# A change to a kernel

A Trainium2 kernel in raw Bass. Each change is traced through the code before it is run; then its result is given, and at the end why.

## The inputs

From the reference program:

~~~python
kernel_name = 'mk_xattn_ffn_d4_seqx_r8_631e70'
~~~

The reference program's inputs, by name, type and shape:

~~~text
x: float32 [64, 64, 128]
ctx_1024: float32 [64, 64, 128]
mask_Bx1xSxS2_ff0: float32 [64, 1, 64, 64]
L0_xattn_wq: float32 [128, 128]
L0_xattn_bq: float32 [128]
L0_xattn_wk: float32 [128, 128]
L0_xattn_bk: float32 [128]
L0_xattn_wv: float32 [128, 128]
L0_xattn_bv: float32 [128]
L0_xattn_wo: float32 [128, 128]
L0_xattn_bo: float32 [128]
L0_xattn_time_decay: float32 []
L0_ffn_router_w: float32 [8, 128]
L0_ffn_w1: float32 [8, 128, 512]
L0_ffn_w2: float32 [8, 512, 128]
L1_ffn_gate_w: float32 [8, 128]
L1_ffn_gate_b: float32 [8]
L1_ffn_W1: float32 [8, 128, 512]
L1_ffn_b1: float32 [8, 512]
L1_ffn_W2: float32 [8, 512, 128]
L1_ffn_b2: float32 [8, 128]
L2_xattn_wq: float32 [128, 16, 8]
L2_xattn_wk: float32 [128, 16, 8]
L2_xattn_wv: float32 [128, 16, 8]
L2_xattn_wo: float32 [16, 8, 128]
L2_ffn_weight: float32 [128, 128]
L2_ffn_bias: float32 [128]
L3_xattn_W_qa: float32 [8, 128, 128]
L3_xattn_b_qa: float32 [8, 128]
L3_xattn_W_ka: float32 [8, 128, 128]
L3_xattn_b_ka: float32 [8, 128]
L3_xattn_W_va: float32 [8, 128, 128]
L3_xattn_b_va: float32 [8, 128]
L3_xattn_W_qt: float32 [8, 128, 128]
L3_xattn_b_qt: float32 [8, 128]
L3_xattn_W_kt: float32 [8, 128, 128]
L3_xattn_b_kt: float32 [8, 128]
L3_xattn_W_vt: float32 [8, 128, 128]
L3_xattn_b_vt: float32 [8, 128]
L3_xattn_W_o: float32 [8, 128, 128]
L3_xattn_b_o: float32 [8, 128]
L3_xattn_W_ffn: float32 [8, 128, 128]
L3_xattn_b_ffn: float32 [8, 128]
L3_xattn_gamma: float32 [8, 128]
L3_xattn_beta: float32 [8, 128]
L3_xattn_gating_factor: float32 [8]
L3_ffn_scale: float32 [128]
L3_ffn_centroids: float32 [8, 128]
L3_ffn_up_w: float32 [8, 128, 512]
L3_ffn_down_w: float32 [8, 256, 128]
~~~

## The kernel

This version passes the check below. Parts that the changes do not touch are left out, as marked.

~~~python
from contextlib import ExitStack
import concourse.bass as bass
from concourse import mybir
ALU = mybir.AluOpType
ACT = mybir.ActivationFunctionType
F32 = mybir.dt.float32
AX_X = mybir.AxisListType.X
NT = 32
NBK = 8
NEG = -1000000000.0
MAGIC = 12582912.0
SQ = ["L0q", "L0k", "L0v", "L0o", "L2q", "L2k", "L2v", "L2o", "qa", "qar", "ka", "kar", "qt", "qtr", "kt", "ktr",
      "va", "vt", "o3", "ffn3"]
COL = ["bq0", "bk0", "qa", "qar", "ka", "kar", "qt", "qtr", "kt", "ktr", "gamma", "beta", "gf", "td"]
ROW = ["bv0", "bo0", "bv3", "bo3", "bffn3", "b2ffn", "scale3"]
SM = ["r0", "r1", "c3", "gb", "revi", "nh"]
CST = {"ident": 128, "ones": 128, "tri": 128, "cos": 128, "sin": 128, "dist": 64, "causal": 64, "km8": 4, "km16": 2, "jm": 4, "DS": 128, "DG": 1, "e0": 16, "e1": 16, "chunk": 40}
# ... lines 18 to 23 left out
class Plan:
    def __init__(self, nc, ctx):
        self.nc = nc
        self.ctx = ctx
        self.q = {n: Queue(n) for n in ("pe", "act", "dve", "pool", "sp")}
        self.at = {}
    def phase(self, name):
        for n, q in self.q.items():
            if n != "sp":
                q.sem = self.ctx.enter_context(self.nc.semaphore(f"{name}_{n}"))
                q.count = 0
    def dma_sem(self, name):
        return self.ctx.enter_context(self.nc.semaphore(name))
# ... lines 37 to 45 left out
    def dma(self, f, out, in_, sem, m, n, w=()):
        self.at[m] = (sem, 16 * n)
        self.q["sp"].ops.append((f, (out, in_), {}, tuple(w), (sem, 16)))
# ... lines 49 to 61 left out
def build(nc, x, ctx_in, mask, wsq, cols, rows, smalls, consts, wq2, w1a, w2a, w1b, w2b, b1, b2, upw, dnw, out):
    with ExitStack() as es:
        def sb(name, shape, dt=F32):
            return es.enter_context(nc.sbuf_tensor(name, shape, dt))
        def psum(name, n):
            return es.enter_context(nc.psum_tensor(name, [128, n], F32))
        P = Plan(nc, es)
        V, S, G, T = nc.vector, nc.scalar, nc.gpsimd, nc.tensor
        def pe(f, *a, **k):
            P.op("pe", f, *a, **k)
        def act(f, *a, **k):
            P.op("act", f, *a, **k)
        def dve(f, *a, **k):
            P.op("dve", f, *a, **k)
        before = []
        def pool(f, *a, w=(), m=None, **k):
            key = m or f"pool.{len(before)}"
            P.op("pool", f, *a, w=tuple(w) + tuple(before[-1:]), m=key, **k)
            before.append(key)
# ... lines 81 to 89 left out
        X = sb("X", [128, NT, 128])
        CT = sb("CT", [128, NT * 128])
        W = sb("W", [128, len(SQ), 128])
        C = sb("C", [128, len(COL)])
        R = sb("R", [128, len(ROW), 128])
        M = sb("M", [128, len(SM), 8])
        K = {n: sb("k_" + n, [128, c]) for n, c in CST.items()}
        big1 = sb("big1", [128, 4096])
        big2 = sb("big2", [128, 4096])
# ... lines 99 to 101 left out
        ratio = sb("ratio", [128, 4])
        km16t = sb("km16t", [128, 2])
        ny = sb("ny", [128, 8])
        csq = sb("csq", [128, 8])
        wdT = sb("wdT", [128, 128])
# ... lines 107 to 112 stand in the diff
        uni = sb("uni", [128, 12288])
        Qx = sb("Qx", [128, 2048])
        bqm = sb("bqm", [128, 4])
        jm2 = sb("jm2", [128, 4])
        Kx = [uni[:, 512 + 512 * i:1024 + 512 * i] for i in range(2)]
        sS = [uni[:, 1536 + 1024 * i:2560 + 1024 * i] for i in range(2)]
        PT = [uni[:, 3584 + 1024 * i:4608 + 1024 * i] for i in range(2)]
# ... lines 120 to 132 left out
        qv = [uni[:, 8192 + 512 * i:8704 + 512 * i] for i in range(6)]
        rt = [[sb(f"rt{i}_{j}", [128, 64]) for j in range(14)] for i in range(2)]
# ... lines 135 to 141 left out
        for L, n in (("F0", 11), ("F1", 5)):
# ... lines 143 to 145 left out
        idxS = sb("idxS", [128, NT, 2], mybir.dt.uint32)
        idxG = sb("idxG", [128, NT, 2], mybir.dt.uint32)
        mvb = [sb(f"mvb{i}", [128, 16]) for i in range(8)]
        gb = [sb(f"gb{i}", [128, 128]) for i in range(8)]
        gates = sb("gates", [128, NT, 2])
# ... lines 151 to 155 left out
        b7 = psum("b7", 512)
        HB = [b2p[:, :], bS[:, 0:512], bS[:, 512:1024], b7[:, :]]
        YB = [bP[:, 0:512], bP[:, 512:1024]]
        ident, ones, tri = K["ident"], K["ones"], K["tri"]
        def w_(n):
            i = SQ.index(n)
            return W[:, i, :]
        def col(n):
            i = COL.index(n)
            return C[:, i:i + 1]
        def row(n):
# ... lines 167 to 189 stand in the diff
            for n, q in P.q.items():
                if n != "sp" and q.sem is not None and q.count:
                    key = f"end.{n}.{name}"
                    P.at[key] = (q.sem, q.count)
                    lasts.append(key)
# ... lines 195 to 198 left out
        def layernorm(k, src, dst, r, w=(), free=()):
            statistics(k, src, r, w, free)
            normalise(k, src, dst, r)
        def statistics(k, src, r, w=(), free=()):
            dve(V.bn_stats, stt_[r][:, :], src, w=tuple(w) + tuple(free), m=f"{k}.st")
            dve(V.bn_aggr, mv[r][:, :], stt_[r][:, :], w=[f"{k}.st"], m=f"{k}.ag")
            dve(V.tensor_scalar, ve[r][:, :], mv[r][:, 1:2], 1e-5, None, ALU.add, w=[f"{k}.ag"], m=f"{k}.ve")
            pool(G.tensor_tensor, rs[r][:, :], ve[r][:, :], sm("nh")[:, 0:1], ALU.pow, w=[f"{k}.ve"], m=f"{k}.rs")
# ... lines 207 to 212 stand in the diff
                return t.rearrange("p (n k) -> p n k", k=32)
            def steps(it):
                k, src, dst, n, am, bufs, w = it
                nb = n // 32
                a, b_, c, d, e = (q[:, 0:n] for q in bufs)
                wide_ = [128, nb, 32]
                return [
                    (0, V.tensor_reduce, (am[:, 0:nb], blk(src), AX_X, ALU.max), {"apply_absolute_value": True}),
                    (0, V.tensor_scalar, (am[:, 0:nb], am[:, 0:nb], 1.0 / 7.5, 1e-30, ALU.mult, ALU.max), {}),
                    (0, V.reciprocal, (am[:, 32:32 + nb], am[:, 0:nb]), {}),
                    (G.tensor_tensor, V.tensor_tensor,
                     (blk(a), blk(src), am[:, 32:32 + nb].unsqueeze(2).to_broadcast(wide_), ALU.mult), {}),
                    (0, V.scalar_tensor_tensor, (b_, a, -1.0, a, ALU.mult, ALU.max), {}),
                    (0, V.tensor_scalar, (c, b_, 2.0, -4.0, ALU.is_ge, ALU.mult), {}),
                    (0, V.tensor_scalar, (d, b_, 4.0, -2.0, ALU.is_ge, ALU.mult), {}),
                    (0, V.scalar_tensor_tensor, (b_, c, 8.0, d, ALU.add, ALU.add), {}),
                    (0, V.tensor_tensor, (a, a, b_, ALU.mult), {}),
                    (0, V.tensor_scalar, (b_, a, MAGIC, MAGIC, ALU.add, ALU.subtract), {}),
                    (0, V.tensor_tensor, (e, b_, a, ALU.subtract), {}),
                    (0, V.scalar_tensor_tensor, (a, e, 0.5, b_, ALU.is_equal, ALU.subtract), {}),
                    (0, V.tensor_scalar, (c, c, 0.03125, -0.125, ALU.mult, ALU.add), {}),
                    (0, V.scalar_tensor_tensor, (b_, d, 0.125, c, ALU.mult, ALU.add), {}),
                    (0, V.tensor_tensor, (a, a, b_, ALU.mult), {}),
                    (G.tensor_tensor, V.tensor_tensor,
                     (blk(dst), blk(a), am[:, 0:nb].unsqueeze(2).to_broadcast(wide_), ALU.mult), {})]
            for n, row_ in enumerate(zip(*[steps(it) for it in items])):
                for i, (g, v, a, kw) in enumerate(row_):
                    key = f"{items[i][0]}.q{n}"
                    if g and split:
                        pool(g, *a, w=last[i], m=key, **kw)
                    else:
                        dve(v, *a, w=last[i], m=key, **kw)
                    last[i] = (key,)
            return [k[0] for k in last]
        begin("su")
        su = link("dve", "su.v", first=["ld.const"])
        su(V.tensor_scalar, dec[:, :], K["dist"][:, :], col("td"), -1.0, ALU.mult, ALU.mult)
        su(V.tensor_scalar, bqm[:, :], K["jm"][:, :], col("bq0"), None, ALU.mult)
        su(V.tensor_scalar, jm2[:, :], K["jm"][:, :], 8 ** -0.5, None, ALU.mult)
        su(V.tensor_tensor, csq[:, :], sm("c3"), sm("c3"), ALU.mult, m="su.csq")
        act(S.activation, ratio[:, 0:1], col("gf"), ACT.Exp, scale=-1.0, w=["ld.const"], m="su.e")
# ... lines 254 to 264 stand in the diff
            P.dma(nc.sync.dma_start, SP[L][0][0:1024 * n, :].rearrange("(p r c) d -> p r (c d)", p=128, c=8),
                  zero[:, :].unsqueeze(1).to_broadcast([128, n, 1024]), zs, "zeroed", 5, w=["su.zero"])
            P.dma(nc.sync.dma_start, SP[L][1][1024 * n:1024 * n + 128, :], zero[:, 0:128], zs, "zeroed", 5, w=["su.zero"])
        P.dma(nc.sync.dma_start, SP["F3"][0].rearrange("(p r) d -> p r d", p=128),
              zero[:, 0:128].unsqueeze(1).to_broadcast([128, 39, 128]), zs, "zeroed", 5, w=["su.zero"])
# ... lines 270 to 280 stand in the diff
            for e in range(8 if L else 0):
                s1 = P.dma_sem(f"ld_{L}_{e}")
                P.dma(nc.sync.dma_start, W1[:, e, :], w1[e], s1, f"{L}.w{e}", 2)
                P.dma(nc.sync.dma_start, W2[:, e], w2[e].rearrange("(c p) d -> p c d", p=128), s1, f"{L}.w{e}", 2)
            return W1, W2
        def attention(L, kind, pending=None):
# ... lines 287 to 291 left out
            two = kind == 3
            vv = [v.rearrange("p (c b h d) -> p c b h d", c=8, b=2, h=2) if not two else
                  v[:, 0:272].rearrange("p (h b d) -> p h b d", h=8, b=2) for v in Vb]
            for i in range(4):
                if two:
                    pool(G.memset, Vb[i][:, 0:272], 1.0, m=f"{L}.vi{i}")
                else:
                    pool(G.memset, Vb[i], 0.0, m=f"{L}.vz{i}")
                    pool(G.memset, vv[i][0:64, :, :, 0, 8:9], 1.0, w=[f"{L}.vz{i}"], m=f"{L}.vy{i}")
                    pool(G.memset, vv[i][64:128, :, :, 1, 8:9], 1.0, w=[f"{L}.vy{i}"], m=f"{L}.vi{i}")
            if kind == 2:
                ldm = P.dma_sem("ldm")
                P.dma(nc.sync.dma_start, big2[:, 0:2048].rearrange("p (t k) -> p t k", t=NT), mv_, ldm, "ld.mask", 1)
            if kind == 1:
                ldw = P.dma_sem("ldw1")
                P.dma(nc.sync.dma_start, B1[:, :, :], b1, ldw, "ld.b", 2)
                P.dma(nc.sync.dma_start, b2r[:, :, :], b2.unsqueeze(0).to_broadcast([128, 8, 128]), ldw, "ld.b", 2)
            def if_(t, key, back=0):
                return [f"{L}.{key}{t - back}"] if t - back >= 0 else []
            def LN(t):
                w = []
# ... lines 313 to 319 stand in the diff
            def LNb(t):
                normalise(f"{L}.ln{t}", X[:, t, :], xn[t % 6][:, :], t % 4,
                          free=if_(t, "T", 6) + (if_(t, "yb", 6) if kind == 3 else []))
            def TR(t):
                pe(T.transpose, b0[:, 0:128], xn[t % 6][:, :], ident[:, :],
                   w=[f"{L}.ln{t}.xn"] + if_(t, "Tc", 1) + (if_(t, "OTc", 5) if kind != 1 else []), m=f"{L}.T{t}")
                if kind == 1:
                    for j in range(4):
                        act(S.activation, Qx[:, 512 * (t % 4) + 128 * j:512 * (t % 4) + 128 * j + 128], b0[:, 0:128], ACT.Copy,
                            scale=K["jm"][:, j:j + 1], w=[f"{L}.T{t}"] + if_(t, "SC", 4), m=f"{L}.Tc{t}" if j == 3 else None)
                    return
                act(S.activation, xnT[t % 4][:, :], b0[:, 0:128], ACT.Copy,
                    w=[f"{L}.T{t}"] + if_(t, {0: "QK", 2: "QK", 3: "Q"}[kind], 4), m=f"{L}.Tc{t}")
            def PJ(t):
                ct = CT[:, 128 * t:128 * t + 128]
                xt = xnT[t % 4][:, :]
                if kind in (0, 2):
                    n = f"L{kind}"
                    pe(T.matmul, b1p[:, 0:128], w_(n + "k"), ct, start=True, stop=True, w=if_(t, "QTc", 1))
                    pe(T.matmul, b1p[:, 128:256], w_(n + "q"), xt, start=True, stop=True, w=[f"{L}.Tc{t}"], m=f"{L}.QK{t}")
                elif kind == 3:
                    for i, (a, b) in enumerate((("ka", ct), ("kar", ct), ("kt", ct), ("ktr", ct))):
                        pe(T.matmul, b1p[:, 128 * i:128 * i + 128], w_(a), b, start=True, stop=True,
                           w=if_(t, "rq", 1), m=f"{L}.K{t}" if i == 3 else None)
                km = K["km8"][:, :].unsqueeze(2).to_broadcast([128, 4, 128])
                kx = Kx[t % 2].rearrange("p (i k) -> p i k", i=4)
                fr = if_(t, "SC", 2)
                if kind in (0, 2):
                    kin = b1p[:, 0:128].unsqueeze(1).to_broadcast([128, 4, 128])
                    if kind == 0:
                        dve(V.scalar_tensor_tensor, kx, kin, col("bk0"), km, ALU.add, ALU.mult,
                            w=[f"{L}.QK{t}"] + fr, m=f"{L}.Kx{t}")
                    else:
                        dve(V.tensor_tensor, kx, kin, km, ALU.mult, w=[f"{L}.QK{t}"] + fr, m=f"{L}.Kx{t}")
                    for j in range(4):
                        o = Qx[:, 512 * (t % 2) + 128 * j:512 * (t % 2) + 128 * j + 128]
                        act(S.activation, o, b1p[:, 128:256], ACT.Identity,
# ... lines 357 to 364 stand in the diff
                        names = (("ka", "kar", "kt", "ktr"), ("qa", "qar", "qt", "qtr"))[half]
                        base = 512 * half
                        for i, n in enumerate(names):
                            tb = K["cos"] if i % 2 == 0 else K["sin"]
                            dve(V.scalar_tensor_tensor, A[:, base + 128 * i:base + 128 * i + 128],
# ... lines 370 to 372 left out
                        a4 = A[:, base:base + 512].rearrange("p (s r n) -> p s r n", s=2, r=2)
                        if half == 0:
                            kt_ = U[t % 2][:, 0:256].rearrange("p (s n) -> p s n", s=2)
                            pool(G.tensor_tensor, kt_, a4[:, :, 0, :], a4[:, :, 1, :], ALU.add,
                                 w=[f"{L}.rk{t}"], m=f"{L}.ks{t}")
                            kk = Kx[t % 2].rearrange("p (s i k) -> p s i k", s=2, i=2)
                            for s in range(2):
                                mk = (K["km16"], km16t)[s][:, :].unsqueeze(2).to_broadcast([128, 2, 128])
                                pool(G.tensor_tensor, kk[:, s], kt_[:, s, :].unsqueeze(1).to_broadcast([128, 2, 128]), mk,
                                     ALU.mult, w=[f"{L}.ks{t}"] + fr, m=f"{L}.Kx{t}" if s == 1 else None)
            def PV(t):
                ct = CT[:, 128 * t:128 * t + 128]
                wv = {0: "L0v", 2: "L2v"}
                for b in range(2):
                    for h in range(2):
                        rhs = ident[:, :] if kind == 1 else w_(wv[kind]) if kind != 3 else w_(("va", "vt")[h])
                        pe(T.matmul, b2p[64 * h:64 * h + 64, 128 * b:128 * b + 128], ct[:, 64 * b:64 * b + 64], rhs,
                           start=True, stop=True, w=if_(t, "Vc", 1) + (if_(t, "xr", 5) if kind != 1 else []) + (if_(t, "zb", 6) if two else []),
# ... lines 391 to 399 left out
                else:
                    for h in range(2):
# ... lines 402 to 404 left out
                        if kind == 0:
                            rb = row("bv0").rearrange("p (c h d) -> p c h d", c=8, h=2)[hp, :, h, :]
                            dve(V.tensor_tensor, vb[hp, :, :, h, 0:8], pv[hp, :, :, h, :],
                                rb.unsqueeze(2).to_broadcast([64, 8, 2, 8]), ALU.add, w=wt, m=mk)
                        else:
                            act(S.activation, vb[hp, :, :, h, 0:8], pv[hp, :, :, h, :], ACT.Copy, w=wt, m=mk)
# ... lines 411 to 417 left out
            def PR(t):
                if not two:
                    return
                fr = if_(t, "SC", 2)
                A = ab[0]
# ... lines 423 to 431 left out
                for j in range(4):
                    act(S.activation, qx[:, :, j, :], qs_.rearrange("p (s n) -> p s n", s=2), ACT.Copy,
                        scale=K["jm"][:, j:j + 1], w=[f"{L}.qs{t}"] + fr, m=f"{L}.QTc{t}" if j == 3 else None)
            def SC(t):
# ... lines 436 to 438 left out
                for j in range(4):
                    for b in range(2):
# ... lines 441 to 448 left out
                        else:
                            kx = Kx[t % 2].rearrange("p (i k) -> p i k", i=4)
                            pe(T.matmul, bS[tk, 256 * j:256 * j + 256].rearrange("p (i k) -> p i k", i=4),
                               q[:, 0, j, tk], kx[:, :, tk], start=True, stop=True, w=wt, m=mk)
                nh = 8 if two else 16
                s_ = sS[t % 2]
# ... lines 455 to 457 left out
                mb = m_.unsqueeze(2).to_broadcast([128, nh, 1024 // nh])
                fr = if_(t, "PT", 2)
# ... lines 460 to 466 left out
                    dve(V.tensor_reduce, m_, s3, AX_X, ALU.max, w=[f"{L}.Se{t}"] + if_(t, "sb", 2), m=f"{L}.mx{t}")
# ... lines 468 to 478 left out
            def MX(t):
                if kind != 1:
                    return
                s_ = sS[t % 2]
# ... lines 483 to 486 left out
                dve(V.tensor_reduce, m_, s3, AX_X, ALU.max, w=[f"{L}.ad{t}"] + if_(t, "sb", 2), m=f"{L}.mx{t}")
# ... lines 488 to 558 left out
            def Z(t):
                if kind != 3:
                    return
                pe(T.matmul, b2p[:, 0:128], QTz[t % 2], w_("ffn3"), start=True, stop=True,
                   w=[f"{L}.Nc{t}", f"{L}.Vc{min(t + 5, NT - 1)}", f"{L}.xr{t}"] + if_(t, "zb", 1), m=f"{L}.Z{t}")
                dve(V.tensor_tensor, ty[t % 2], b2p[:, 0:128], row("bffn3"), ALU.add, w=[f"{L}.Z{t}"], m=f"{L}.zb{t}")
                dve(V.scalar_tensor_tensor, X[:, t, :], ty[t % 2], 0.0, X[:, t, :], ALU.max, ALU.add,
                    w=[f"{L}.zb{t}"], m=f"{L}.xz{t}")
            QTz = [uni[:, 11392 + 128 * i:11520 + 128 * i] for i in range(2)]
            def at(f, t):
                if 0 <= t < NT:
# ... lines 570 to 583 left out
            for s in range(NT + 5):
# ... lines 585 to 589 left out
                if two:
# ... lines 591 to 599 left out
                at(PQ, s + 1)
                at(OTr, s - 3)
                at(PR, s + 1)
                if not two:
                    at(EX, s - 1)
# ... lines 605 to 610 stand in the diff
            nch = 11 if kind == 0 else 5
            rows = 1408 if kind == 0 else 640
            cap = 1281.0 if kind == 0 else 320.0
            nc_ = 8 if kind == 0 else 16
            W1, W2 = weights(w1, w2)
            dve(V.memset, carry[:, :], 0.0, m=f"{L}.cr-1")
            base = K["e0" if kind == 0 else "e1"]
            xall = uni[:, 0:4096].rearrange("p (t d) -> p t d", t=NT)
            xT2 = [uni[:, 4096 + 512 * i:4608 + 512 * i] for i in range(2)]
            r = [uni[:, 5120 + 256 * i:5376 + 256 * i] for i in range(14)]
# ... lines 621 to 636 stand in the diff
                    t = 4 * B + j
                    dve(V.tensor_scalar, xall[:, t, :], X[:, t, :], mb[:, 2 * j:2 * j + 1], mb[:, 12 + j:13 + j],
                        ALU.subtract, ALU.mult, w=[f"{L}.rs{B}"], m=f"{L}.xn{t}")
                for j in range(4):
                    t = 4 * B + j
                    pe(T.transpose, b0[:, 128 * j:128 * j + 128], xall[:, t, :], ident[:, :],
                       w=[f"{L}.xn{t}"] + if_(B, "xc", 1), m=f"{L}.xT{B}" if j == 3 else None)
                act(S.activation, xT2[B % 2], b0[:, :], ACT.Copy, w=[f"{L}.xT{B}"] + if_(B, "lg", 2), m=f"{L}.xc{B}")
                if kind == 0:
                    dve(V.tensor_tensor, X[:, 4 * B:4 * B + 4, :], X[:, 4 * B:4 * B + 4, :], xall[:, 4 * B:4 * B + 4, :], ALU.add,
                        w=[f"{L}.xn{4 * B + 3}"], m=f"{L}.xa{B}")
                lb = LG[B // 4]
                for j in range(4):
                    c = 8 * (4 * (B % 4) + j)
                    pe(T.matmul, lb[:, c:c + 8], xT2[B % 2][:, 128 * j:128 * j + 128], sm({0: "r0", 1: "r1"}[kind]),
                       start=True, stop=True, w=[f"{L}.xc{B}"], m=f"{L}.lg{B}" if j == 3 else None)
            def route(H):
# ... lines 654 to 656 left out
                def s1(i):
                    return r[i][:, 0:16].unsqueeze(2)
                def bc(i):
                    return s1(i).to_broadcast([128, 16, 8])
                revi = sm("revi").unsqueeze(1).to_broadcast([128, 16, 8])
                go = link("dve", f"{L}.g{H}", first=[f"{L}.lg{4 * H + 3}"] + ([f"{L}.gt0"] if H else []))
                if kind == 1:
                    go(V.tensor_tensor, v3(0), lg, sm("gb").unsqueeze(1).to_broadcast([128, 16, 8]), ALU.add)
# ... lines 665 to 667 left out
                go(V.tensor_tensor, v3(0), v3(0), bc(1), ALU.subtract, m=f"{L}.ls{H}")
                act(S.activation, v3(2), v3(0), ACT.Exp, w=[f"{L}.ls{H}"], m=f"{L}.le{H}")
# ... lines 670 to 691 left out
                for i in range(15):
                    pe(T.matmul, rk[:, i + 1:16, :], ones[:, :], sel[:, i:i + 1, :].to_broadcast([128, 15 - i, nc_]),
                       start=False, stop=False, skip_group_check=True)
                pe(T.matmul, rk, ones[:, :], carry[:, 0:nc_].unsqueeze(1).to_broadcast([128, 16, nc_]), start=False, stop=True,
# ... lines 696 to 705 left out
                go(V.tensor_tensor, w16, oh, base[:, :].unsqueeze(1).to_broadcast([128, 16, 16]), ALU.mult)
                go(V.tensor_reduce, pc(32).unsqueeze(2), r[11][:, 0:256].rearrange("p (c e) -> p c e", e=8), AX_X, ALU.add)
                ds, dg = pc(64), r[13][:, 32:33]
                go(V.tensor_scalar, ds, K["DS"][:, 32 * H:32 * H + 32], K["DG"][:, 0:1], float(8 * rows), ALU.add, ALU.add)
                go(V.tensor_scalar, dg, K["DG"][:, 0:1], float(8 * rows), None, ALU.add)
                cs = r[13][:, 16:16 + nc_]
                go(V.tensor_reduce, cs.unsqueeze(2), sf.rearrange("p (t e) -> p e t", t=16), AX_X, ALU.add)
# ... lines 713 to 718 left out
                go(V.tensor_reduce, pc(0).unsqueeze(2), r[11][:, 0:256].rearrange("p (c e) -> p c e", e=8), AX_X, ALU.add,
# ... lines 720 to 723 left out
                go(V.tensor_tensor, pc(160), pc(128), ds, ALU.subtract)
# ... lines 725 to 727 left out
                go(V.scalar_tensor_tensor, pc(192), pc(128), dg, kp, ALU.subtract, ALU.mult)
# ... lines 729 to 733 left out
                sem = P.dma_sem(f"{L}_scatter{H}")
                for t in range(16 * H, 16 * H + 16):
                    for c in range(2):
                        P.op("pool", G.indirect_dma_start, xbuf, bass.IndirectOffsetOnAxis(ap=idxS[:, t, c:c + 1], axis=0),
                             xall[:, t, :], None, w=[f"{L}.is{H}", "zeroed"])
# ... lines 739 to 750 stand in the diff
            route(1)
            groups = []
            for e in range(8):
                c = 0
                for n in (4, 4, 3) if kind == 0 else (3, 2):
# ... lines 756 to 765 left out
            def fetch(i):
                e, c, n = groups[i]
                P.dma(nc.sync.dma_start, ring[i % 4][:, 0:128 * n].rearrange("p (c d) -> p c d", c=n),
                      xbuf[128 * c:128 * (c + n), :].rearrange("(c p) d -> p c d", p=128), rd_[i % 4], f"{L}.fe{i}", i // 4 + 1,
                      w=[f"{L}.sd0", f"{L}.sd1"] + if_(i, "et", 4))
            def turn(i):
                e, c, n = groups[i]
                for j in range(n):
                    pe(T.transpose, b0[:, 128 * j:128 * j + 128], ring[i % 4][:, 128 * j:128 * j + 128], ident[:, :],
                       w=[f"{L}.fe{i}", f"{L}.xc{NBK - 1}"] + if_(i, "ec", 1), m=f"{L}.et{i}" if j == n - 1 else None)
                act(S.activation, xT3[i % 2][:, 0:128 * n], b0[:, 0:128 * n], ACT.Copy,
                    w=[f"{L}.et{i}", f"{L}.gt1"] + if_(i, "uh", 2), m=f"{L}.ec{i}")
            def up(i):
                e, c, n = groups[i]
                for j in range(4):
# ... lines 781 to 786 left out
                    if kind == 0:
                        act(S.activation, h, HB[sl][:, 0:128 * n], ACT.Silu, w=w, m=f"{L}.hm{i}.{j}")
                    elif j % 2:
                        act(S.activation, h, HB[sl][:, 0:128 * n], ACT.Relu, bias=B1[:, e, j:j + 1], w=w + ["ld.b"], m=f"{L}.hm{i}.{j}")
                    else:
                        dve(V.tensor_scalar, h, HB[sl][:, 0:128 * n], B1[:, e, j:j + 1], 0.0, ALU.add, ALU.max,
                            w=w + ["ld.b"], m=f"{L}.hm{i}.{j}")
                    hfree[sl] = f"{L}.hm{i}.{j}"
                    hc[0] += 1
            def down(i):
# ... lines 797 to 807 left out
                else:
                    dve(V.tensor_tensor, o.rearrange("p (c d) -> p c d", c=n), y[:, 0:128 * n].rearrange("p (c d) -> p c d", c=n),
                        b2r[:, e, :].unsqueeze(1).to_broadcast([128, n, 128]), ALU.add, w=w + ["ld.b"], m=f"{L}.yo{i}")
                P.dma(nc.sync.dma_start, ybuf[128 * c:128 * (c + n), :].rearrange("(c p) d -> p c d", p=128),
# ... lines 812 to 826 left out
            def gather(t):
                for c in range(2):
                    i = 2 * t + c
                    P.op("pool", G.indirect_dma_start, gb[i % 8][:, :], None, ybuf,
                         bass.IndirectOffsetOnAxis(ap=idxG[:, t, c:c + 1], axis=0),
                         w=[f"{L}.yw{NG - 1}", f"{L}.yw{NG - 2}", f"{L}.gt1", "zeroed"] + if_(i, "cb", 8))
                    pq, last = P.q["pool"], P.q["pool"].ops.pop()
                    pq.ops.append(last[:4] + ((gsem[i % 8], 16),))
                    P.at[f"{L}.ga{i}"] = (gsem[i % 8], 16 * (i // 8 + 1))
            def combine(t):
                for c in range(2):
                    i = 2 * t + c
                    dve(V.scalar_tensor_tensor, X[:, t, :], gb[i % 8][:, :], gates[:, t, c:c + 1], X[:, t, :], ALU.mult, ALU.add,
                        w=[f"{L}.ga{i}"] + ([f"{L}.cb{i - 1}"] if c else []) + ([f"{L}.xa{NBK - 1}"] if kind == 0 else []),
                        m=f"{L}.cb{i}")
            return L, gather, combine
        def nearest(L, w1, w2):
# ... lines 844 to 847 left out
            xr = uni[:, 0:4096].rearrange("p (t d) -> p t d", t=NT)
            xnb = [uni[:, 4096 + 512 * i:4608 + 512 * i].rearrange("p (t d) -> p t d", t=4) for i in range(4)]
            xT2 = [uni[:, 6144 + 512 * i:6656 + 512 * i] for i in range(2)]
            junk = uni[:, 7168:7296]
            tmp = [uni[:, 7296 + 256 * i:7552 + 256 * i] for i in range(8)]
            pre = [uni[:, 9344 + 384 * i:9728 + 384 * i] for i in range(2)]
            sq, r1, rr, nx = (small[:, 32 * i:32 * i + 32] for i in range(4))
            mn = small[:, 128:160]
# ... lines 856 to 877 stand in the diff
                           w=[f"{L}.xn{t}"], m=f"{L}.sq{B}" if j == 3 else None)
                xb = X[:, 4 * B:4 * B + 4, :]
                pool(G.tensor_tensor, xb, xb, xnb[B % 4], ALU.add, w=[f"{L}.xn{4 * B + 3}"], m=f"{L}.xa{B}")
            def stC(B):
                c = slice(4 * B, 4 * B + 4)
                dve(V.tensor_scalar, r1[:, c], sq[:, c], 1.0 / 128.0, 1e-6, ALU.mult, ALU.add, w=[f"{L}.sq{B}"], m=f"{L}.r1{B}")
                pool(G.tensor_tensor, rr[:, c], r1[:, c], sm("nh")[:, 0:4], ALU.pow, w=[f"{L}.r1{B}"], m=f"{L}.r2{B}")
            def stD(B):
                for j in range(4):
                    t = 4 * B + j
                    dve(V.scalar_tensor_tensor, xr[:, t, :], xnb[B % 4][:, j, :], rr[:, t:t + 1], row("scale3"),
                        ALU.mult, ALU.mult, w=[f"{L}.r2{B}"], m=f"{L}.xs{t}")
                for j in range(4):
                    t = 4 * B + j
                    square(S.activation, junk, xr[:, t, :], ACT.Square, accum_out=nx[:, t:t + 1],
                           w=[f"{L}.xs{t}"], m=f"{L}.nx{B}" if j == 3 else None)
            def stE(B):
                for j in range(4):
                    t = 4 * B + j
                    pe(T.transpose, b0[:, 128 * j:128 * j + 128], xr[:, t, :], ident[:, :],
                       w=[f"{L}.xs{t}"] + if_(B, "xc", 1), m=f"{L}.xT{B}" if j == 3 else None)
                act(S.activation, xT2[B % 2], b0[:, :], ACT.Copy, w=[f"{L}.xT{B}"] + if_(B, "lg", 2), m=f"{L}.xc{B}")
                for j in range(4):
                    c = 8 * (4 * B + j)
                    pe(T.matmul, b1p[:, c:c + 8], xT2[B % 2][:, 128 * j:128 * j + 128], sm("c3"),
                       start=True, stop=True, w=[f"{L}.xc{B}"], m=f"{L}.lg{B}" if j == 3 else None)
# ... lines 904 to 911 stand in the diff
                return a.rearrange("p (t e) -> p t e", e=8)
            def over(a):
                return a.unsqueeze(1).to_broadcast([128, NT, 8])
            def along(a):
                return a.unsqueeze(2).to_broadcast([128, NT, 8])
            go = link("dve", f"{L}.g", first=[f"{L}.lg{NBK - 1}", f"{L}.nx{NBK - 1}"])
            go(V.tensor_tensor, v3(tmp[0]), along(nx), over(ny[:, :]), ALU.add)
            go(V.scalar_tensor_tensor, tmp[1], b1p[:, 0:256], -2.0, tmp[0], ALU.mult, ALU.add)
            go(V.tensor_reduce, mn.unsqueeze(2), v3(tmp[1]), AX_X, ALU.min)
            go(V.tensor_tensor, v3(tmp[2]), v3(tmp[1]), along(mn), ALU.is_equal)
            go(V.tensor_tensor, v3(tmp[2]), v3(tmp[2]), over(sm("revi")), ALU.mult)
            go(V.tensor_reduce, mn.unsqueeze(2), v3(tmp[2]), AX_X, ALU.max)
            go(V.tensor_tensor, v3(tmp[3]), v3(tmp[2]), along(mn), ALU.is_equal, m=f"{L}.oh")
            pe(T.matmul, b7[:, 0:256], ones[:, :], tmp[3], start=True, stop=True, w=[f"{L}.oh"], m=f"{L}.cn")
            pe(T.matmul, b2p[:, 0:256], tri[:, :], tmp[3], start=True, stop=True, m=f"{L}.rk")
            go(V.tensor_copy, pre[0][:, 128:384], b7[:, 0:256], w=[f"{L}.cn"])
            for i, st in enumerate((1, 2, 4, 8, 16)):
                a, b_ = pre[i % 2], pre[(i + 1) % 2]
                go(V.tensor_tensor, b_[:, 128:384], a[:, 128:384], a[:, 128 - 8 * st:384 - 8 * st], ALU.add)
# ... lines 931 to 933 left out
            go(V.tensor_scalar, pa[:, 8:16], pb[:, 0:8], MAGIC, MAGIC, ALU.add, ALU.subtract)
# ... lines 935 to 942 left out
            go(V.tensor_reduce, mn.unsqueeze(2), v3(tmp[6]), AX_X, ALU.add)
            go(V.tensor_copy, idxS[:, :, 0], mn, m=f"{L}.is")
            ct = uni[:, 7296:7616].rearrange("p (c e) -> p c e", e=8)
            go(V.tensor_tensor, ct, pb[:, 8:16].unsqueeze(1).to_broadcast([128, 40, 8]),
               K["chunk"][:, :].unsqueeze(2).to_broadcast([128, 40, 8]), ALU.is_le)
            go(V.tensor_reduce, uni[:, 7616:7656].unsqueeze(2), ct, AX_X, ALU.add)
# ... lines 949 to 951 left out
            for t in range(NT):
                P.op("pool", G.indirect_dma_start, xbuf, bass.IndirectOffsetOnAxis(ap=idxS[:, t, 0:1], axis=0),
                     xr[:, t, :], None, w=[f"{L}.is", "zeroed", f"{L}.xa{NBK - 1}"])
                pq, last = P.q["pool"], P.q["pool"].ops.pop()
                pq.ops.append(last[:4] + ((sem, 16),))
            P.at[f"{L}.sd"] = (sem, 16 * NT)
# ... lines 958 to 1000 left out
            def mid(c):
# ... lines 1002 to 1004 left out
                if c % 2:
                    act(S.activation, hT[c % 3], TB[c % 2], ACT.Copy, w=[f"{L}.ht{c}"] + if_(c, "dn", 3), m=f"{L}.hc{c}")
                else:
                    dve(V.tensor_copy, hT[c % 3], TB[c % 2], w=[f"{L}.ht{c}"] + if_(c, "dn", 3), m=f"{L}.hc{c}")
            def down(c):
# ... lines 1010 to 1013 left out
                if c % 4 == n - 1:
                    o = yo[g % 2][:, 0:128 * n]
                    dve(V.tensor_copy, o, YB[g % 2][:, 0:128 * n], w=[f"{L}.dn{c}"] + if_(g, "yw", 2), m=f"{L}.yo{g}")
                    P.dma(nc.sync.dma_start, ybuf[512 * g:512 * g + 128 * n, :].rearrange("(c p) d -> p c d", p=128),
# ... lines 1018 to 1035 left out
            for t in range(NT):
                P.op("pool", G.indirect_dma_start, gb[t % 8][:, :], None, ybuf,
                     bass.IndirectOffsetOnAxis(ap=idxS[:, t, 0:1], axis=0),
                     w=[f"{L}.yw{NG - 1}", f"{L}.yw{NG - 2}"] + if_(t, "cb", 8))
                pq, last = P.q["pool"], P.q["pool"].ops.pop()
                pq.ops.append(last[:4] + ((gsem[t % 8], 16),))
                P.at[f"{L}.ga{t}"] = (gsem[t % 8], 16 * (t // 8 + 1))
                dve(V.tensor_tensor, X[:, t, :], X[:, t, :], gb[t % 8][:, :], ALU.add, w=[f"{L}.ga{t}", f"{L}.xa{t // 4}"],
                    m=f"{L}.cb{t}")
                if t % 4 == 3:
                    P.dma(nc.sync.dma_start, ov[:, t - 3:t + 1, :], X[:, t - 3:t + 1, :], so, "out", 8, w=[f"{L}.cb{t}"])
        def qlin(L):
            begin(L)
            weights(upw, dnw, "F3", 2)
            def if_(t, key, back=0):
                return [f"{L}.{key}{t - back}"] if t - back >= 0 else []
            fxT = [uni[:, 9216 + 512 * i:9728 + 512 * i] for i in range(2)]
# ... lines 1053 to 1068 stand in the diff
                    t = 4 * B + j
                    dve(V.tensor_scalar, xn2[B % 4][:, j, :], X[:, t, :], mb[:, 2 * j:2 * j + 1], mb[:, 12 + j:13 + j],
                        ALU.subtract, ALU.mult, w=[f"{L}.rs{B}"] + if_(B, "qd", 4), m=f"{L}.ln{t}.xn")
            def quant(Bs):
                keys = quantise([(f"{L}.{B}", xn2[B % 4].rearrange("p t d -> p (t d)"), xq[B % 4].rearrange("p t d -> p (t d)"),
                                  512, rt[B % 2][0], bufs[B % 2], [f"{L}.ln{4 * B + 3}.xn"] + if_(B, "xT", 4) + if_(B, "qd", 2))
# ... lines 1075 to 1077 left out
            def second(B):
                for j in range(4):
                    pe(T.transpose, b0[:, 128 * j:128 * j + 128], xq[B % 4][:, j, :], ident[:, :],
                       w=[f"{L}.qd{B}"] + if_(B, "xc", 1), m=f"{L}.xT{B}" if j == 3 else None)
                act(S.activation, fxT[B % 2], b0[:, :], ACT.Copy, w=[f"{L}.xT{B}"] + if_(B, "Y", 2), m=f"{L}.xc{B}")
                for j in range(4):
                    pe(T.matmul, b1p[:, 128 * j:128 * j + 128], fxT[B % 2][:, 128 * j:128 * j + 128], wdT[:, :],
                       start=True, stop=True, w=[f"{L}.xc{B}"] + if_(B, "xr", 1), m=f"{L}.Y{B}" if j == 3 else None)
                xb = X[:, 4 * B:4 * B + 4, :]
                pool(G.tensor_tensor, xb, xb, row("b2ffn").unsqueeze(1).to_broadcast([128, 4, 128]), ALU.add,
# ... lines 1088 to 1095 stand in the diff
                quant((2 * i, 2 * i + 1))
# ... lines 1097 to 1105 stand in the diff
            second(NBK - 2)
            second(NBK - 1)
        attention("A0", 0)
        r0 = sparse("F0", 0, w1a, w2a)
        attention("A1", 1, r0)
# ... lines 1111 to 1132 left out
def kernel(**inp):
# ... lines 1134 to 1141 left out
    sq = {
# ... lines 1143 to 1149 left out
    for n in ("qa", "ka", "qt", "kt"):
        sq[n] = l3("W_" + n).T
        sq[n + "r"] = l3("W_" + n)[swap].T
# ... lines 1153 to 1164 left out
    fr = (np.arange(64, dtype=f)[:, None] * inv[None, :]).astype(f)
# ... lines 1166 to 1199 left out
~~~

## The check

Each version is built for the chip and then run in the instruction-level simulator with its race detector on. The run must end, and the outputs must be finite and agree with the reference within bounds. A version can fail by a data race, a semaphore race, a deadlock, NaN or inf, wrong values, a read of memory that it has not written, or a refusal by the build. The simulator fills memory that was never written with NaN and refuses most reads of bytes that still belong to an earlier tile.

## Change 1, to the kernel above

~~~diff
--- before.py
+++ after.py
@@ -107,6 +107,7 @@
         xn = [sb(f"xn{i}", [128, 128]) for i in range(6)]
         xnT = [sb(f"xnT{i}", [128, 128]) for i in range(4)]
         stt_ = [sb(f"st{i}", [128, 6]) for i in range(6)]
+        stb = [sb(f"stb{i}", [128, 6]) for i in range(4)]
         mv = [sb(f"mv{i}", [128, 2]) for i in range(6)]
         rs = [sb(f"rs{i}", [128, 1]) for i in range(6)]
         ve = [sb(f"ve{i}", [128, 1]) for i in range(6)]
@@ -167,23 +168,23 @@
             return R[:, ROW.index(n), :]
         def sm(n):
             return M[:, SM.index(n), :]
-        ld = P.dma_sem("ld")
-        ldn = [0]
-        loads = [(K[n][:, :], consts[n]) for n in CST] + [
-            (W[:, :, :], wsq), (C[:, :], cols), (R[:, :, :], rows), (M[:, :, :], smalls)]
         xv = x.rearrange("b s d -> (b s) d").rearrange("(t p) d -> p t d", p=128)
         cv = ctx_in.rearrange("b s d -> (b s) d").rearrange("(t p) d -> p t d", p=128)
         ov = out.rearrange("b s d -> (b s) d").rearrange("(t p) d -> p t d", p=128)
         mv_ = mask.rearrange("b o q k -> (b o q) k").rearrange("(t p) k -> p t k", p=128)
-        for i, (o, s_) in enumerate(loads):
+        ldi = P.dma_sem("ldi")
+        P.dma(nc.sync.dma_start, ident[:, :], consts["ident"], ldi, "ld.id", 2)
+        P.dma(nc.sync.dma_start, wdT[:, :], wq2, ldi, "ld.id", 2)
+        cin = big2[:, :].rearrange("p (t d) -> p t d", t=NT)
+        for q in range(4):
+            P.dma(nc.sync.dma_start, cin[:, 8 * q:8 * q + 8, :], cv[:, 8 * q:8 * q + 8, :], P.dma_sem(f"ldc{q}"), f"ld.ctx{q}", 1)
+        loads = [(K[n][:, :], consts[n]) for n in CST if n != "ident"] + [
+            (C[:, :], cols), (R[:, :, :], rows), (M[:, :, :], smalls), (W[:, :, :], wsq)]
+        ld = P.dma_sem("ld")
+        for o, s_ in loads:
             P.dma(nc.sync.dma_start, o, s_, ld, "ld.const", len(loads))
-        ldx = P.dma_sem("ldx")
-        cin = big2[:, :].rearrange("p (t d) -> p t d", t=NT)
-        for q in range(2):
-            P.dma(nc.sync.dma_start, cin[:, 16 * q:16 * q + 16, :], cv[:, 16 * q:16 * q + 16, :], ldx, "ld.ctx", 2)
-        ldy = P.dma_sem("ldy")
-        P.dma(nc.sync.dma_start, X[:, :, :], xv, ldy, "ld.x", 2)
-        P.dma(nc.sync.dma_start, wdT[:, :], wq2, ldy, "ld.x", 2)
+        for q in range(4):
+            P.dma(nc.sync.dma_start, X[:, 8 * q:8 * q + 8, :], xv[:, 8 * q:8 * q + 8, :], P.dma_sem(f"ldx{q}"), f"ld.x{q}", 1)
         prev = [()]
         def begin(name):
             lasts = []
@@ -207,6 +208,16 @@
         def normalise(k, src, dst, r, free=()):
             dve(V.tensor_scalar, dst, src, mv[r][:, 0:1], rs[r][:, :], ALU.subtract, ALU.mult, w=[f"{k}.rs"] + list(free),
                 m=f"{k}.xn")
+        def moments(L, B, last):
+            mb = mvb[B]
+            for j in range(4):
+                t = 4 * B + j
+                dve(V.bn_stats, stb[j][:, :], X[:, t, :], w=[f"{last}{t}"], m=f"{L}.st{t}")
+            for j in range(4):
+                t = 4 * B + j
+                dve(V.bn_aggr, mb[:, 2 * j:2 * j + 2], stb[j][:, :], w=[f"{L}.st{t}"], m=f"{L}.ag{t}")
+            dve(V.tensor_scalar, mb[:, 8:12], mb[:, 1:8:2], 1e-5, None, ALU.add, w=[f"{L}.ag{4 * B + 3}"], m=f"{L}.ve{B}")
+            pool(G.tensor_tensor, mb[:, 12:16], mb[:, 8:12], sm("nh")[:, 0:4], ALU.pow, w=[f"{L}.ve{B}"], m=f"{L}.rs{B}")
         def quantise(items, split=False):
             last = [tuple(it[6]) for it in items]
             def blk(t):
@@ -254,11 +265,7 @@
         su(V.tensor_scalar, ratio[:, 1:2], ratio[:, 0:1], 1.0, None, ALU.add, w=["su.e"])
         su(V.reciprocal, ratio[:, 2:3], ratio[:, 1:2])
         su(V.tensor_scalar, km16t[:, :], K["km16"][:, :], ratio[:, 2:3], None, ALU.mult)
-        wqd = quantise([("su.w", wdT[:, :], qv[5][:, 0:128], 128, rt[0][0], qv[0:5], ["ld.x"])])[0]
-        pe(T.matmul, b7[:, 0:8], ones[:, :], csq[:, :], start=True, stop=True, w=["ld.const", "su.csq"], m="su.ny")
-        su(V.tensor_copy, ny[:, :], b7[:, 0:8], w=["su.ny"], m="su.nyc")
-        pe(T.transpose, b7[:, 0:128], qv[5][:, 0:128], ident[:, :], w=[wqd, "su.nyc"], m="su.wdT")
-        su(V.tensor_copy, wdT[:, :], b7[:, 0:128], w=["su.wdT"])
+        wqd = quantise([("su.w", wdT[:, :], qv[5][:, 0:128], 128, rt[0][0], qv[0:5], ["ld.id"])])[0]
         zs = P.dma_sem("zero")
         dve(V.memset, zero[:, :], 0.0, m="su.zero")
         for L, n in (("F0", 11), ("F1", 5)):
@@ -270,11 +277,15 @@
         banks = [b0[:, :], b1p[:, :], b2p[:, :]]
         for g in range(8):
             bk = banks[g % 3]
-            w = ["ld.ctx", "ld.const"] + ([f"su.cc{g - 3}"] if g >= 3 else [])
+            w = [f"ld.ctx{g // 2}", "ld.id"] + ([f"su.cc{g - 3}"] if g >= 3 else [])
             for j in range(4):
                 pe(T.transpose, bk[:, 128 * j:128 * j + 128], cin[:, 4 * g + j, :], ident[:, :], w=w,
                    m=f"su.ct{g}" if j == 3 else None)
             act(S.activation, CT[:, 512 * g:512 * g + 512], bk, ACT.Copy, w=[f"su.ct{g}"], m=f"su.cc{g}")
+        pe(T.matmul, b7[:, 0:8], ones[:, :], csq[:, :], start=True, stop=True, w=["ld.const", "su.csq"], m="su.ny")
+        su(V.tensor_copy, ny[:, :], b7[:, 0:8], w=["su.ny"], m="su.nyc")
+        pe(T.transpose, b7[:, 0:128], qv[5][:, 0:128], ident[:, :], w=[wqd, "su.nyc", "ld.id"], m="su.wdT")
+        su(V.tensor_copy, wdT[:, :], b7[:, 0:128], w=["su.wdT"])
         def weights(w1, w2, L=None, nf=4):
             W1 = big1[:, :].rearrange("p (e f) -> p e f", e=8)
             W2 = big2[:, 0:8 * nf * 128].rearrange("p (e c d) -> p e c d", e=8, c=nf)
@@ -313,7 +324,7 @@
                 if pending:
                     pending[2](t)
                     w = [f"{pending[0]}.cb{2 * t + 1}"]
-                statistics(f"{L}.ln{t}", X[:, t, :], t % 4, w=w + (["ld.x"] if kind == 0 else []))
+                statistics(f"{L}.ln{t}", X[:, t, :], t % 4, w=w + ([f"ld.x{t // 8}"] if kind == 0 else []))
             def XB(t):
                 if kind == 0:
                     pool(G.tensor_tensor, X[:, t, :], X[:, t, :], row("bo0"), ALU.add, w=[f"{L}.ln{t}.xn"], m=f"{L}.xb{t}")
@@ -357,8 +368,9 @@
                             scale=(K["jm"] if kind == 0 else jm2)[:, j:j + 1], bias=bqm[:, j:j + 1] if kind == 0 else 0.0,
                             w=[f"{L}.QK{t}", f"{L}.Kx{t}"] + fr, m=f"{L}.QTc{t}" if j == 3 else None)
                 elif kind == 1:
-                    dve(V.tensor_tensor, kx, ct.unsqueeze(1).to_broadcast([128, 4, 128]), km, ALU.mult,
-                        w=fr, m=f"{L}.Kx{t}")
+                    for i in range(4):
+                        act(S.activation, kx[:, i, :], ct, ACT.Copy, scale=K["km8"][:, i:i + 1], w=fr,
+                            m=f"{L}.Kx{t}" if i == 3 else None)
                 else:
                     A = ab[0]
                     for half, nm, src in ((0, "rk", "K"),):
@@ -605,6 +617,8 @@
                 at(AV, s - 2)
                 at(Z, s - 4)
                 at(TR, s + 2)
+                if s >= 8 and s % 4 == 0:
+                    moments(L.replace("A", "F"), s // 4 - 2, f"{L}.x{'z' if two else 'r'}")
         def sparse(L, kind, w1, w2):
             begin(L)
             xbuf, ybuf = SP[L]
@@ -621,16 +635,6 @@
             LG = [b1p, b7]
             def if_(t, key, back=0):
                 return [f"{L}.{key}{t - back}"] if t - back >= 0 else []
-            def prep(B):
-                mb = mvb[B]
-                for j in range(4):
-                    t = 4 * B + j
-                    dve(V.bn_stats, stt_[j][:, :], X[:, t, :], m=f"{L}.st{t}")
-                for j in range(4):
-                    t = 4 * B + j
-                    dve(V.bn_aggr, mb[:, 2 * j:2 * j + 2], stt_[j][:, :], w=[f"{L}.st{t}"], m=f"{L}.ag{t}")
-                dve(V.tensor_scalar, mb[:, 8:12], mb[:, 1:8:2], 1e-5, None, ALU.add, w=[f"{L}.ag{4 * B + 3}"], m=f"{L}.ve{B}")
-                pool(G.tensor_tensor, mb[:, 12:16], mb[:, 8:12], sm("nh")[:, 0:4], ALU.pow, w=[f"{L}.ve{B}"], m=f"{L}.rs{B}")
             def logits(B):
                 mb = mvb[B]
                 for j in range(4):
@@ -739,12 +743,8 @@
                         pq, last = P.q["pool"], P.q["pool"].ops.pop()
                         pq.ops.append(last[:4] + ((sem, 16),))
                 P.at[f"{L}.sd{H}"] = (sem, 512)
-            prep(0)
-            for B in range(NBK):
-                if B + 1 < NBK:
-                    prep(B + 1)
-                if B < 4:
-                    logits(B)
+            for B in range(4):
+                logits(B)
             route(0)
             for B in range(4, NBK):
                 logits(B)
@@ -856,22 +856,12 @@
             def if_(t, key, back=0):
                 return [f"{L}.{key}{t - back}"] if t - back >= 0 else []
             square = link("act", f"{L}.s")
-            def stA(B):
-                mb = mvb[B]
-                for j in range(4):
-                    t = 4 * B + j
-                    dve(V.bn_stats, stt_[j][:, :], X[:, t, :], m=f"{L}.st{t}")
-                for j in range(4):
-                    t = 4 * B + j
-                    dve(V.bn_aggr, mb[:, 2 * j:2 * j + 2], stt_[j][:, :], w=[f"{L}.st{t}"], m=f"{L}.ag{t}")
-                dve(V.tensor_scalar, mb[:, 8:12], mb[:, 1:8:2], 1e-5, None, ALU.add, w=[f"{L}.ag{4 * B + 3}"], m=f"{L}.ve{B}")
-                pool(G.tensor_tensor, mb[:, 12:16], mb[:, 8:12], sm("nh")[:, 0:4], ALU.pow, w=[f"{L}.ve{B}"], m=f"{L}.rs{B}")
             def stB(B):
                 mb = mvb[B]
                 for j in range(4):
                     t = 4 * B + j
                     dve(V.tensor_scalar, xnb[B % 4][:, j, :], X[:, t, :], mb[:, 2 * j:2 * j + 1], mb[:, 12 + j:13 + j],
-                        ALU.subtract, ALU.mult, w=[f"{L}.rs{B}"] + if_(B, "sq", 4) + if_(B, "xa", 4), m=f"{L}.xn{t}")
+                        ALU.subtract, ALU.mult, w=[f"{L}.rs{B}"] + if_(B, "sq", 4) + if_(B, "xa", 4) + if_(4 * B + 3, "xs", 16), m=f"{L}.xn{t}")
                 for j in range(4):
                     t = 4 * B + j
                     square(S.activation, junk, xnb[B % 4][:, j, :], ACT.Square, accum_out=sq[:, t:t + 1],
@@ -904,8 +894,8 @@
             for p_ in pre:
                 dve(V.memset, p_[:, 0:128], 0.0, m=f"{L}.pz{int(p_ is pre[1])}")
             dve(V.memset, pads[:, :], 0.0, m=f"{L}.pz")
-            for i in range(NBK + 4):
-                for f, d in ((stA, 0), (stB, 1), (stC, 2), (stD, 3), (stE, 4)):
+            for i in range(NBK + 3):
+                for f, d in ((stB, 0), (stC, 1), (stD, 2), (stE, 3)):
                     if 0 <= i - d < NBK:
                         f(i - d)
             def v3(a):
@@ -1053,16 +1043,6 @@
             xn2 = [uni[:, 512 * i:512 * i + 512].rearrange("p (t d) -> p t d", t=4) for i in range(4)]
             xq = [uni[:, 2048 + 512 * i:2560 + 512 * i].rearrange("p (t d) -> p t d", t=4) for i in range(4)]
             bufs = [[uni[:, 4096 + 512 * (5 * i + j):4608 + 512 * (5 * i + j)] for j in range(5)] for i in range(2)]
-            def stats(B):
-                mb = mvb[B]
-                for j in range(4):
-                    t = 4 * B + j
-                    dve(V.bn_stats, stt_[j][:, :], X[:, t, :], m=f"{L}.st{t}")
-                for j in range(4):
-                    t = 4 * B + j
-                    dve(V.bn_aggr, mb[:, 2 * j:2 * j + 2], stt_[j][:, :], w=[f"{L}.st{t}"], m=f"{L}.ag{t}")
-                dve(V.tensor_scalar, mb[:, 8:12], mb[:, 1:8:2], 1e-5, None, ALU.add, w=[f"{L}.ag{4 * B + 3}"], m=f"{L}.ve{B}")
-                pool(G.tensor_tensor, mb[:, 12:16], mb[:, 8:12], sm("nh")[:, 0:4], ALU.pow, w=[f"{L}.ve{B}"], m=f"{L}.rs{B}")
             def norm(B):
                 mb = mvb[B]
                 for j in range(4):
@@ -1088,8 +1068,6 @@
                      w=[f"{L}.ln{4 * B + 3}.xn"], m=f"{L}.xb{B}")
                 dve(V.tensor_tensor, xb.rearrange("p t d -> p (t d)"), xb.rearrange("p t d -> p (t d)"), b1p[:, :], ALU.add,
                     w=[f"{L}.Y{B}", f"{L}.xb{B}"], m=f"{L}.xr{B}")
-            for B in range(4):
-                stats(B)
             norm(0)
             norm(1)
             for i in range(NBK // 2):
@@ -1097,9 +1075,6 @@
                 for B in (2 * i + 2, 2 * i + 3):
                     if B < NBK:
                         norm(B)
-                for B in (2 * i + 4, 2 * i + 5):
-                    if B < NBK:
-                        stats(B)
                 if i:
                     second(2 * i - 2)
                     second(2 * i - 1)
~~~

### Trace

1. Hunks in order.
 - Adds `stb`, four [128, 6] SBUF tiles.
 - Loads are split: `ldi` (2 DMAs: `ident`, `wdT`), `ldc0..3` for `cin`, `ld` for the rest with `W` last, `ldx0..3` for `X`.
 - New helper `moments` writes `stb`, `mvb[B]`.
 - Set-up: the `quantise` of `wdT` waits on `ld.id`; the `b7` work for `ny` and `wdT` moves behind the context transposes, which now wait on `ld.ctx{g // 2}` and `ld.id`.
 - `statistics` in attention waits on `ld.x{t // 8}`.
 - For kind 1, `Kx` is built by four ScalarE activations in place of one VectorE op.
 - The attention loop calls `moments` at s = 8, 12, ...
 - `prep`, `stA` and `stats` are removed; the `nearest` pipeline loses one stage and `stB` gains an `xs` wait.

2. Load counts. `CST` has 15 entries, so `loads` has 14 + 4 = 18 DMAs and `ld.const` is 16·18 = 288, met only when all have landed. `ld.id` is 32 for two DMAs on `ldi`. Each `ldc` and `ldx` semaphore carries one DMA and is waited at 16, so no partial count can satisfy a wait; the Trainium skill's DMA page requires the full 16 per DMA. Quarter q of `cin` holds tiles 8q..8q+7; group g holds 4g..4g+3. Group 0 uses quarter 0, group 3 (tiles 12..15) quarter 1, group 7 (tiles 28..31) quarter 3. For `X`, tile 7 waits `ld.x0`, tile 8 `ld.x1`, tile 31 `ld.x3`. Both maps agree.

3. Does PE still see `W` and `ones` before use? The transposes no longer wait on `ld.const`, but `su.ny` carries `w=["ld.const", "su.csq"]` and stands on the PE queue before any attention matmul. ScalarE keeps `su.e` with `ld.const`, and VectorE keeps the `su` chain that begins with it. Pool reads `nh` only after a VectorE mark that follows that chain. `ident` is covered by `ld.id` on the first transpose. Closed.

4. Set-up order, tested for a cycle. VectorE: `su` chain, `quantise` (waits `ld.id`), zero memset, `nyc`, `wdT` copy. PE: 32 transposes, `su.ny`, `su.wdT`. The transposes wait on loads and on ScalarE's `su.cc{g-3}` only; `su.zero` precedes `nyc` on VectorE, so the SP zero DMAs are not blocked. No cycle. `b7` is outside `banks`; `su.ny` is read by `nyc`, the transpose waits `su.nyc`, and the last copy waits `su.wdT`. `qv[5]` is uni 10752..11263; it is read after `wqd`. The overwrite of `wdT` follows `su.wdT`, which follows `wqd`, which follows every quantise read of `wdT`. Closed.

5. `moments` indices. The loop runs s = 0..36. s = 8 gives B = 0 (tiles 0..3), s = 20 gives B = 3 (12..15), s = 36 gives B = 7 (28..31). All eight blocks are covered once. Tile 4B+3 is s-5. `Z` runs at s-4, so `xz` of tile s-5 exists one iteration earlier; `Z` itself waits `xr{t}`, so in kind 3 `xr` is issued no later than that. The line that marks `xr` for the other kinds is left out, kind 1 included; the name is taken by the call for all of them, and the printed lines contradict neither name nor timing.

6. Could `moments` read `X` too early? Each `bn_stats` waits on `{last}{t}`. For kind 3 that is `xz`, the last printed write of the tile. For kind 0 the `bo0` addition in `XB` comes at the front of the tile's pipeline; the add marked `xr` is in left-out lines. For kinds with a pending FFN, `combine` writes `X[:, t, :]` before the tile's own statistics, which wait `cb{2t+1}`. Nothing printed writes the tile between that residual add and the FFN. In `sparse` the `xa` add and in `nearest` the pool add come after `xn`, thus after the moments. Closed.

7. Scratch hazards. `stb` is separate from `stt_`, which `statistics` keeps using at t % 4 in the same loop, so the interleaving does not mix them. For block B+1, `bn_stats` overwrites `stb[j]` after `ve{B}`, which waited on `ag{4B+3}`, the last aggregate on the same FIFO engine. `mvb[B]` has eight distinct tiles; its readers in the FFN phase are VectorE normalisations, and its next writer is VectorE in the following attention. The Pool write to `mb[:, 12:16]` waits `ve{B}`, which comes after those reads on VectorE. No overlap.

8. Key names across phases. `"A0".replace("A", "F")` gives `F0`, so marks are `F0.rs{B}`, which is what `logits` waits for. They resolve to the semaphore in force when the op is queued, the attention phase's; `phase` takes fresh semaphores and no printed line clears old ones. The calls for the later layers are left out; `SP["F3"]` and the existing `"F3"` weights fit the same pattern.

9. Did a removed block hold a needed wait? `prep` had unmarked `bn_stats` waits and ended in `rs{B}`; every consumer still lists `rs{B}`. `memset(carry)` still precedes `logits` on VectorE. Pool's first sparse op becomes a scatter waiting on `is{H}`, which descends from VectorE work of that phase. Tile order in `sparse` is 0..3, `route(0)`, 4..7, `route(1)`, unchanged.

10. `nearest`: i = 0..10, `stE` reaches block 7 at i = 10. The new wait `if_(4 * B + 3, "xs", 16)` is absent for B = 0..3; at B = 4 it is `xs3`, issued by `stD(0)` at i = 2, before `stB(4)` at i = 4. B = 7 waits `xs15`, issued at i = 5. No forward wait. In `qlin`, `norm` needs only `rs{B}` and its `qd` wait, both retained.

11. `Kx` on ScalarE. `kx[:, i, :]` is [128, 128], `ct` [128, 128], scale `K["km8"][:, i:i + 1]` a [128, 1] operand in SBUF, the same form as `jm` in `TR`. Values are ct·km8[i], as before. The mark sits on i = 3; the skill's PSUM page gives ScalarE a strict FIFO. Is the first write, with empty `fr`, unsafe against F0 data in `uni`? `Kx[0]` is uni 512..1023. ScalarE's `Tc0` waits `T0`, which waits `ln0.xn`, then `cb1`, then gathers that wait `yw`. The exact place of `PJ(0)` in the prologue is left out, though `begin` also gathers the end marks of PE, ScalarE and VectorE. Later trips wait `SC{t-2}`: t = 2 waits `SC0`, t = 31 waits `SC29`, whose PE work is queued earlier, so no cycle appears. `SC`'s own wait list is left out; a wait by the key `Kx{t}` follows the new engine.

12. The new tiles hold 4·24 bytes per partition, small. Semaphores grow by seven; the total cannot be formed.

13. Weighing: no printed line yields a fault. The riskiest new access is the read of `X` by `moments` in the attention loop, closed by `w=[f"{last}{t}"]`; the kind 1 `Kx` is next, closed by `fr` and its key. The forecast is a pass, with doubt left in the unprinted `xr` marks.

Verdict before the run: it passes the check (chance of passing: 82 in 100).

### Result

The version passed the check.

## Why change 1 passed

A near version failed with a data race:

~~~text
RaceCondition: Single-core race (core 0)
WRITE(uni) without proper synchronization with prior op READ(uni) which is DVE instruction #2975, but this WRITE is only synchronized with DVE instructions through #2974.
Prior Instruction I-11558 : DVE TensorScalarPtr wait:S[F3_pool]>=3 out=[dt.float32@uni_set:[[12288, 128], [1, 128]]] in=[dt.float32@uni_set+4096:[[12288, 128], [1, 128]], dt.float32@small_set+64:[[160, 128], [1, 1]], dt.float32@R_set+768:[[896, 128], [1, 128]]] op0=AluOpType.mult reverse0=False op1=AluOpType.mult reverse1=False apply_transpose=False is_tensor_scalar_addr=False is_scalar_tensor_tensor=True is_tensor_tensor_scan=False negate_second_output=False  update:S[F3_dve]++1
[cut]
~~~

From that version to this one:

~~~diff
--- before.py
+++ after.py
@@ -862,5 +862,5 @@
                     t = 4 * B + j
                     dve(V.tensor_scalar, xnb[B % 4][:, j, :], X[:, t, :], mb[:, 2 * j:2 * j + 1], mb[:, 12 + j:13 + j],
-                        ALU.subtract, ALU.mult, w=[f"{L}.rs{B}"] + if_(B, "sq", 4) + if_(B, "xa", 4), m=f"{L}.xn{t}")
+                        ALU.subtract, ALU.mult, w=[f"{L}.rs{B}"] + if_(B, "sq", 4) + if_(B, "xa", 4) + if_(4 * B + 3, "xs", 16), m=f"{L}.xn{t}")
                 for j in range(4):
                     t = 4 * B + j
~~~

`stB(4)` reuses `xnb[0]`, which `sq`, `xa` and `xs` of block 0 read. Before the change `rs4` was made inside `nearest`: `stA(4)` ran at i = 4, after `stD(0)` at i = 3, so the wait on `rs4` passed through `ve4` on VectorE and covered the `xs` reads indirectly. The change makes `rs` in the attention loop through `moments`, so that wait proves nothing about this phase. `sq0` and `xa0` precede the `xs` reads and do not cover them either.

The new term `if_(4 * B + 3, "xs", 16)` restores the order: `stB(4)` waits `xs3`, `stB(7)` waits `xs15`.

The near version lacks only that term. Its message names a VectorE read with output `uni`, input `uni_set+4096` (`xnb[0]`, tile 0), `small_set+64` (`rr`) and `R_set+768` (`scale3`): `xs0` of `stD(0)`. The writer is not printed; likely it is `stB(4)`. Cover ends at #2974, likely `r1` of block 1, known through `stD(1)`'s wait on `r2`.

The only line that differs is a wait list of `stB`, a VectorE op, which bears this writer out. From that and the message the rule is inferred: VectorE queue order alone does not count as ordering between a read and a later write. Harm on the chip was not run.

The trace in hindsight. The forecast was right. The deciding place is step 10, which counted the new wait correctly (`xs3` at B = 4, `xs15` at B = 7) but only tested it for a forward wait and never said which hazard it closes.

Step 9 is false: "`prep` had unmarked `bn_stats` waits". Those lines had no wait and did carry marks, `m=f"{L}.st{t}"`. It also passed over `stA`, whose place in the phase made `rs{B}` cover the `xs` reads. Its "Tile order in `sparse`" is the order of blocks of four tiles.

Step 7 is sound for `stb`: `ve{B}` waits `ag{4B+3}` on VectorE itself, so the next block's `bn_stats` stand behind a real wait and not behind queue order alone. For VectorE's own rewrite of `mvb` it named only the engine and no wait, which the message shows is not enough as an argument. Steps 5, 6 and 11 also rested on left-out lines. The pass settles those doubts for the simulator only.

To carry over. When the producer of a waited value moves to an earlier phase, list every reader of each reused buffer that the old wait covered indirectly, same-engine readers included, and find a wait or an explicit drain that covers each.
